# A change to a kernel

A Trainium2 kernel in raw Bass. Each change is traced through the code before it is run; then its result is given, and at the end why.

## The inputs

The reference program's inputs, by name, type and shape:

~~~text
x: float32 [64, 64, 256]
ctx_512: float32 [64, 64, 64]
L0_attn_Wq: float32 [256, 2048]
L0_attn_Wk: float32 [256, 2048]
L0_attn_Wv: float32 [256, 4096]
L0_attn_Wo: float32 [4096, 256]
L0_attn_Wa: float32 [256, 16]
L0_attn_Wb: float32 [256, 16]
L0_attn_qcw: float32 [2048, 4]
L0_attn_qcb: float32 [2048]
L0_attn_kcw: float32 [2048, 4]
L0_attn_kcb: float32 [2048]
L0_attn_vcw: float32 [4096, 4]
L0_attn_vcb: float32 [4096]
L0_ffn_w1: float32 [1024, 256]
L0_ffn_b1: float32 [1024]
L0_ffn_w2: float32 [256, 1024]
L0_ffn_b2: float32 [256]
~~~

## The kernel

This version passes the check below. Parts that the changes do not touch are left out, as marked.

~~~python
from contextlib import ExitStack
import numpy as np
import concourse.bass as bass
from concourse import mybir
ALU = mybir.AluOpType
ACT = mybir.ActivationFunctionType
F32 = mybir.dt.float32
F16 = mybir.dt.float16
AX_X = mybir.AxisListType.X
ds = bass.ds
P = 128
T = 64
E = 256
NB = 64
GT = 512
G = NB * T // GT
NP = GT // P
NH = 16
DK = 128
CD = 64
F = 1024
FB = F // P
WS = 64.0
# ... lines 24 to 32 left out
C_ID, C_LE, C_UTC, C_MQ = 0, 128, 256, 320
# ... lines 34 to 36 left out
def constants():
    c = np.zeros((P, NCST), np.float32)
    p = np.arange(P)[:, None]
# ... lines 40 to 46 stand in the diff
        for m in range(P):
            c[(half * 4 + m // 32) * D8 + m % D8, C_REP + 128 * half + m] = 1.0
    c[:, C_GM:C_GM + 4] = (p // D8) % 4 == np.arange(4)[None, :]
    return c
def build(nc, x, ctxT, ctxR, wall, wo, wab, cw, w1, b1, w2, b2, cst, out):
    ctx = ExitStack()
    with ctx:
        def sb(name, shape, dt=F32):
            return ctx.enter_context(nc.sbuf_tensor(name, shape, dt))
        def sem(name):
# ... lines 57 to 63 stand in the diff
        AB32 = sb("AB32", [P, 2, 32])
        ABH = sb("ABH", [P, 2, 32], F16)
        ABL = sb("ABL", [P, 2, 32], F16)
        W1 = sb("W1", [P, 2, F], F16)
        W2 = sb("W2", [P, FB, E], F16)
        B1 = sb("B1", [P, FB])
# ... lines 70 to 76 stand in the diff
        MV = sb("MV", [P, 2, NP, 2])
# ... lines 78 to 82 left out
        Y = sb("Y", [P, 4, GT])
        KQ = sb("KQ", [P, 2, 2, GT])
        SQ = sb("SQ", [P, GT])
        NEG = sb("NEG", [P, NP, BL])
        U0S = sb("U0S", [P, NP, T])
        M = sb("M", [P, 2, NP, T])
        KN = sb("KN", [P, 2, BL])
# ... lines 90 to 95 left out
        ONES = sb("ONES", [P, BL])
        VB = sb("VB", [P, 64, 2, 9])
        MX = sb("MX", [P, 2, 8])
        SMALL = sb("SMALL", [P, 8])
# ... lines 100 to 102 left out
        XHD = dram("XHD", [G, P, 4, GT], F16)
        EQD = dram("EQD", [G, P, NH, 256])
# ... lines 105 to 110 left out
        X1D = dram("X1D", [G, P, NP, E])
# ... lines 112 to 127 stand in the diff
        LP = scr(0, 1024).rearrange("p (j i) -> p j i", j=BL)
        LPD = scr(0, 1024 + BL + 1)[:, 0:BL * (BL + 1)].rearrange("p (j i) -> p j i", j=BL)[:, :, 0]
        LY = scr(1024, 1024).rearrange("p (j i) -> p j i", j=BL)
# ... lines 131 to 133 left out
        PGV = [scr(4096 + 512 * i, 512).rearrange("p (a k t) -> p a k t", a=NP, k=2) for i in range(2)]
        PGVF = [scr(4096 + 512 * i, 512) for i in range(2)]
        EN = [scr(5120 + 512 * i, 512).rearrange("p (l t) -> p l t", t=T) for i in range(2)]
        T1 = [scr(6144 + 512 * i, 512).rearrange("p (l t) -> p l t", t=T) for i in range(2)]
# ... lines 138 to 144 stand in the diff
        HH = WHF[:, 4096:6144].bitcast(F16).rearrange("p (f t) -> p f t", f=FB)
        HL = WHF[:, 6144:8192].bitcast(F16).rearrange("p (f t) -> p f t", f=FB)
        H = WOF[:, 0:4096].rearrange("p (f t) -> p f t", f=FB)
# ... lines 148 to 150 left out
        QT = [KQ[:, n] for n in range(2)]
        RS = U0S[:, 0, 0:32]
        OB = M[:, 0].rearrange("p a t -> p (a t)").rearrange("p (n d) -> p n d", d=D8)
        ident = CST[:, C_ID:C_ID + 128]
        BANK = [ctx.enter_context(nc.psum_tensor(f"PS{i}", [P, GT], F32)) for i in range(8)]
        PJ = BANK[0:4]
        CH, VWB = BANK[4], BANK[5]
        AC = BANK[6:8]
        psN = CH[:, 0:128].rearrange("p (a t) -> p a t", a=NP)
        psU = CH[:, 128:384].rearrange("p (a t) -> p a t", a=NP)
# ... lines 161 to 173 stand in the diff
        }
        names += " ".join(owned.values()).split()
        S = {n: sem(n) for n in names}
        LW = [S[f"ld_w{n}"] for n in range(4)]
# ... lines 178 to 180 left out
        def at(count):
            return count + 1
        def heads(h, per=1, more=0):
            g, off = h
            return g * (NH * per) + (off * per + more + 1)
# ... lines 186 to 197 left out
        def back(h, n=1):
            return (h[0], h[1] - n)
        def exists(h):
# ... lines 201 to 206 stand in the diff
            for h in range(2):
# ... lines 208 to 216 left out
        def _(sp):
# ... lines 218 to 225 left out
            for n in range(4):
                sp.dma_start(SCR[:, n * 2048:(n + 1) * 2048], wall[0][:, n * 2048:(n + 1) * 2048]).then_inc(LW[n], 16)
# ... lines 228 to 254 stand in the diff
                s = off % 2
                if after(k, 2):
                    sp.wait_ge(S["pg_done"], heads(back(k), 1))
# ... lines 258 to 352 left out
            def keep(g):
# ... lines 354 to 360 stand in the diff
            load_eq((0, 1))
            def step(v, k):
                ph = k[1] % 8
# ... lines 364 to 370 stand in the diff
                    if exists(v1):
# ... lines 372 to 374 left out
                    if v[1] % NH == 1 and after(v, NH):
# ... lines 376 to 381 stand in the diff
                if exists(k1) and after(k1, 2):
                    load_eq(k1)
                if ph == 1 and exists(back(k, 8)):
# ... lines 385 to 442 left out
        def _(pool):
# ... lines 444 to 448 left out
            pool.wait_ge(S["ld_const"], 80)
            for g in range(G):
                pool.wait_ge(S["ln_step"], at(g * 13 + 9))
# ... lines 452 to 463 stand in the diff
                pool.wait_ge(S["ld_lp"], batches(k, 64, 64))
                pool.wait_ge(S["ld_bl"], batches(k, 64, 64))
                pool.nop(nofuse=True)
                nc.gpsimd.tensor_scalar(KD[:, :], LPD, 1e-24, None, ALU.max).then_inc(S["lane"], 1)
# ... lines 468 to 470 left out
                nc.gpsimd.tensor_tensor(RI[:, :], KD[:, :], MHALF[:, :], ALU.pow).then_inc(S["lane"], 1)
# ... lines 472 to 475 left out
                nc.gpsimd.tensor_tensor(KNL[:, :], KD[:, :], RI[:, :], ALU.mult).then_inc(S["lane"], 1)
                done(5)
                nc.gpsimd.tensor_tensor(RI[:, :], RI[:, :], RI[:, :], ALU.mult).then_inc(S["lane"], 1)
                done(6)
                nc.gpsimd.tensor_tensor(RI[:, :], RI[:, :], BLN[:, :], ALU.mult).then_inc(S["lane"], 1)
                done(7)
                nc.gpsimd.tensor_tensor(LP, LP, RI[:, :][:, :, None].broadcast_to([P, BL, BL]), ALU.mult).then_inc(S["lane"], 1)
# ... lines 483 to 489 left out
                nc.gpsimd.tensor_tensor(LY[:, j + 1:BL, 0:m], LY[:, j + 1:BL, 0:m], t, ALU.subtract).then_inc(S["lane"], 1)
            def lanes_end(k):
                pool.wait_ge(S["lane"], batches(k, LANE_OPS, LANE_OPS - 3))
                nc.gpsimd.tensor_tensor(LY, LY, RI[:, :][:, :, None].broadcast_to([P, BL, BL]), ALU.mult).then_inc(S["lane"], 1)
                pool.wait_ge(S["ld_ql"], batches(k, 16, 16))
                pool.nop(nofuse=True)
                nc.gpsimd.tensor_scalar(QL[:, :], QL[:, :], 1e-24, None, ALU.max).then_inc(S["lane"], 1)
                pool.wait_ge(S["lane"], batches(k, LANE_OPS, LANE_OPS - 1))
                nc.gpsimd.tensor_tensor(QNL[:, :], QL[:, :], MHALF[:, :], ALU.pow).then_inc(S["lane"], 1)
# ... lines 499 to 501 left out
                nc.gpsimd.tensor_tensor(SQ[:, :], KQ[:, k[1] % 2, 1, :], KQ[:, k[1] % 2, 1, :], ALU.mult).then_inc(S["sq"], 1)
# ... lines 503 to 550 left out
                    nc.gpsimd.tensor_tensor(xv, xv, B2[:, :][:, None, :].broadcast_to([P, 2, E]), ALU.add).then_inc(S["b2_done"], 1)
# ... lines 552 to 556 left out
                    nc.gpsimd.tensor_copy(HH[:, f, :], H[:, f, :]).then_inc(S["hh_done"], 1)
# ... lines 558 to 568 left out
        def _(act):
            start_counts(act, "act")
# ... lines 571 to 578 stand in the diff
                    act.wait_ge(S[f"st_xh{s}"], at(16 * (g // 2)))
# ... lines 580 to 613 stand in the diff
                    act.wait_ge(S["gr_mm"], heads(back(k)))
                    act.wait_ge(S["sq"], heads(back(k)))
                A_.activation(KQ[:, k[1] % 2, 3 - b, :], Y[:, b, :], ACT.Silu).then_inc(S[f"silu{b}"], 1)
            def values(w, half):
                g, off = w
                kn = (off // 8) % 2
                act.wait_ge(S["vw_mm"], heads(w, 2, half + 1))
                act.wait_ge(S["out_mm"], heads(w))
                act.wait_ge(S[f"ld_kn{kn}"], groups(w, 64, 64))
                for i in range(2):
                    a = 2 * half + i
                    l = 4 * (off % 8) + a
                    ins = A_.activation(VW[:, a, :], VWB[:, E * i:E * i + E], ACT.Copy, scale=KN[:, kn, l:l + 1])
                ins.then_inc(S["vw_ev"], 1)
# ... lines 628 to 632 left out
            def query_sums(k):
                s = k[1] % 2
                act.wait_ge(S["qs_mm"], heads(k, 1, 1))
                act.wait_ge(S[f"st_qs{s}"], pairs(k, 16))
# ... lines 637 to 652 stand in the diff
                    query_sums(kq)
# ... lines 654 to 665 stand in the diff
                    act.wait_ge(S["tr_a"], at(2 * i + c + 1))
                    if i >= 2:
                        act.wait_ge(S["sc_mm"], at(8 * i - 8))
                    A_.activation(QT[i % 2][:, c, :], TRB[c][:, :], ACT.Copy).then_inc(S["qt_done"], 1)
            def ffn_rows(i):
# ... lines 671 to 677 stand in the diff
                    act.wait_ge(S["sub_done"], at(n + 1))
                    A_.activation(ES[n % 8], ES[n % 8], ACT.Exp, scale=float(D8) ** -0.5).then_inc(S["exp_done"], 1)
# ... lines 680 to 704 left out
        def _(dve):
# ... lines 706 to 708 left out
            V_.tensor_copy(ABH[:, :, :], AB32[:, :, :]).then_inc(S["conv_scaled"], 1)
            cwv = CW[:, :, :].rearrange("p h (b n) -> p (h b) n", n=5)[:, :, 0:4]
# ... lines 711 to 717 stand in the diff
                    V_.bn_stats(STT6[:, 0, p, :], src[:, p, :]).then_inc(S[done], 1)
            def norm_stats(done, n0):
# ... lines 720 to 725 left out
            def norm_apply(done, src, dst):
                for p in range(NP):
                    V_.tensor_scalar(dst[:, p, :], src[:, p, :], MV[:, 0, p, 0:1], RSTD[:, 0, p:p + 1], ALU.subtract, ALU.mult).then_inc(S[done], 1)
            def low_parts(g):
# ... lines 730 to 739 stand in the diff
                pair_stats("ln_step", 13 * g, XP[:, s])
                norm_stats("ln_step", 13 * g)
                if g:
                    low_parts(g - 1)
                dve.wait_ge(S["rstd"], at(g + 1))
# ... lines 745 to 764 stand in the diff
            V_.reciprocal(BEA.rearrange("p g h a -> p g a h"),
                          GEX[:, 1].rearrange("p (g a) h -> p g a h", a=NP)).then_inc(S["gate_v"], 1)
# ... lines 767 to 805 stand in the diff
                else:
                    dve.wait_ge(S[f"conv{b}"], heads(h, 3, m - 1))
                yv = Y[:, b, :].rearrange("p (n t) -> p n t", t=T)
                pv = PJ[b][:, :].rearrange("p (n t) -> p n t", t=T)
                cw0 = COEF[b]
                V_.scalar_tensor_tensor(yv[:, :, m:T], pv[:, :, 0:T - m], CW[:, h[1] % NH, cw0 + 3 - m:cw0 + 4 - m], yv[:, :, m:T],
                                        ALU.mult, ALU.add).then_inc(S[f"conv{b}"], 1)
            def state_product(v):
                u = (v[1] // 2) % 2
                l0 = 4 * (v[1] % 2)
# ... lines 816 to 822 stand in the diff
# ... lines 823 to 826 left out
            def residual(g):
                dve.wait_ge(S["out_mm"], at(g * NH + NH))
                dve.wait_ge(S["ld_xa"], at(g * 16 + 16))
                for n in range(2):
                    xv = XP[:, 0, 2 * n:2 * n + 2, :].rearrange("p a e -> p (a e)")
                    V_.tensor_tensor(xv, AC[n][:, :], xv, ALU.add).then_inc(S["xa_done"], 1)
            def step(v, k):
# ... lines 834 to 853 stand in the diff
# ... lines 854 to 893 left out
            def low_rows(i):
# ... lines 895 to 901 stand in the diff
                    V_.tensor_tensor(HL[:, f, :], H[:, f, :], HH[:, f, :], ALU.subtract).then_inc(S["hl_done"], 1)
# ... lines 903 to 941 left out
        def _(pe):
# ... lines 943 to 949 stand in the diff
                if g >= 2:
                    pe.wait_ge(S["xl_done"], at(2 * g - 2))
                for c in range(2):
                    for p in range(NP):
                        ins = nc.tensor.transpose(PJ[2 * s + c][:, P * p:P * p + P], XN[:, s, p, P * c:P * c + P], ident)
                    ins.then_inc(S["tr_done"], 1)
            def gates(g):
                s = g % 2
                pe.wait_ge(S["xl_done"], at(2 * g + 2))
# ... lines 959 to 991 stand in the diff
                n = 0
                w0 = (h[1] % NH) * 512 + WCOL[b]
                for c in range(2):
                    for wt, xi in ((WH, c), (WH, 2 + c), (WL, c)):
                        ins = mm(PJ[b][:, :], wt[:, c, w0:w0 + P], xb[:, xi, :], start=(n == 0), stop=(n == 5))
                        n += 1
# ... lines 998 to 1010 stand in the diff
                    pe.wait_ge(S["pg_done"], heads(back(k, 1)))
                if v is not None:
                    pe.wait_ge(S["m_done"], heads(v))
            def off_diagonal(v):
                u, s, l0 = (v[1] // 2) % 2, v[1] % 2, 4 * (v[1] % 2)
# ... lines 1016 to 1048 left out
            def outputs(w):
                g, off = w
                pe.wait_ge(S["vw_ev"], heads(w, 2, 2))
                pe.wait_ge(S["m_done"], heads(w, 1, 1))
                if off % NH == 0:
                    pe.wait_ge(S["xa_done"], groups(w, 2))
                pe.nop(nofuse=True)
                for a in range(NP):
                    for n in range(2):
                        b = slice(64 * n, 64 * n + 64)
                        ins = mm(AC[a // 2][b, E * (a % 2):E * (a % 2) + E], M[b, off % 2, a, :], VW[b, a, :],
                                 start=(off % NH == 0 and a % 2 == 0), stop=(off % NH == NH - 1), tile_position=(64 * n, 64 * n), skip_group_check=True)
                ins.then_inc(S["out_mm"], 1)
            def grams(v, k):
# ... lines 1063 to 1070 left out
                for a in range(NP):
                    for n in range(2):
                        c0 = P * a + 64 * n
# ... lines 1074 to 1086 stand in the diff
                if exists(back(k, 2)):
                    query_sums(back(k, 2))
                if exists(v):
# ... lines 1090 to 1104 stand in the diff
            pe.wait_ge(S["conv2"], at(3 * NHEADS))
# ... lines 1106 to 1112 stand in the diff
                for c in range(2):
                    for p in range(NP):
                        ins = nc.tensor.transpose(TRB[c][:, P * p:P * p + P], XN[:, side, p, P * c:P * c + P], ident)
# ... lines 1116 to 1160 left out
            def hidden(i, fs):
                for f in fs:
# ... lines 1163 to 1165 left out
                        pe.wait_ge(S["gelu_done"], at(FB * i + f - 1))
# ... lines 1167 to 1173 stand in the diff
                for f in fs:
# ... lines 1175 to 1177 left out
                    for p in range(NP):
                        for k, ht in enumerate((HH, HL)):
                            ins = mm(AC[p // 2][:, E * (p % 2):E * (p % 2) + E], ht[:, f, P * p:P * p + P], W2[:, f, :],
# ... lines 1181 to 1227 left out
    wk = a["L0_attn_Wk"].reshape(E, NH, DK)
    wv = a["L0_attn_Wv"].reshape(E, NH, 2 * DK)
    wall = _np.concatenate([wq, wk, wv], axis=2).reshape(2, P, NH * 512)
    wo = a["L0_attn_Wo"].reshape(2 * NH, P, E).transpose(1, 0, 2)
# ... lines 1232 to 1236 left out
    w1 = a["L0_ffn_w1"].T.reshape(2, P, F).transpose(1, 0, 2).reshape(P, 2 * F)
    w2 = a["L0_ffn_w2"].T.reshape(FB, P, E).transpose(1, 0, 2).reshape(P, FB * E)
# ... lines 1239 to 1252 left out
~~~

## The check

Each version is built for the chip and then run in the instruction-level simulator with its race detector on. The run must end, and the outputs must be finite and agree with the reference within bounds. A version can fail by a data race, a semaphore race, a deadlock, NaN or inf, wrong values, a read of memory that it has not written, or a refusal by the build. The simulator fills memory that was never written with NaN and refuses most reads of bytes that still belong to an earlier tile.

## Change 1, to the kernel above

~~~diff
--- before.py
+++ after.py
@@ -40,7 +40,7 @@
     q = np.arange(P)[None, :]
     s, j = p % T, np.arange(T)[None, :]
     c[:, C_ID:C_ID + 128] = p == q
-    c[:, C_LE:C_LE + 128] = ((p // T) == (q // T)) & (p >= q)
+    c[:, C_LE:C_LE + 128] = ((p // T) == (q // T)) & (p > q)
     c[:, C_UTC:C_UTC + 64] = s < j
     c[:, C_MQ:C_MQ + 64] = s <= j
     for half in range(2):
@@ -57,7 +57,7 @@
             return ctx.enter_context(nc.semaphore(name))
         WH = sb("WH", [P, 2, NH * 512], F16)
         WL = sb("WL", [P, 2, NH * 512], F16)
-        WO = sb("WO", [P, 2 * NH, E])
+        WOS = sb("WOS", [P, 2, 2 * NH, E], F16)
         SCR = sb("SCR", [P, 8192])
         CST = sb("CST", [P, NCST])
         CW = sb("CW", [P, NH, 20])
@@ -70,7 +70,9 @@
         B2 = sb("B2", [P, E])
         XP = sb("XP", [P, 2, NP, E])
         XN = sb("XN", [P, 2, NP, E])
-        XB = sb("XB", [P, 2, 4, GT + 1], F16)
+        XB = sb("XB", [P, 2, 4, GT], F16)
+        IDH = sb("IDH", [P, P], F16)
+        MASKN = sb("MASKN", [P, 8, T], F16)
         XV = sb("XV", [P, 4, GT], F16)
         XK = sb("XK", [P, 4, GT], F16)
         STT6 = sb("STT6", [P, 2, NP, 6])
@@ -112,16 +114,17 @@
         def scr(lo, n):
             return SCR[:, lo:lo + n]
         V = XN[:, 0].rearrange("p a e -> p (a e)").rearrange("p (b t) -> p b t", t=GT)
+        VHL = XN[:, 0].rearrange("p a e -> p (a e)").bitcast(F16).rearrange("p (k b t) -> p k b t", k=2, t=GT)
         VW = XN[:, 1]
         ZG = XV[:, :, :].rearrange("p c t -> p (c t)").bitcast(F32).rearrange("p (n h) -> p n h", h=32)
         XKF = XK[:, :, :].rearrange("p c t -> p (c t)").bitcast(F32)
-        LA = XKF[:, 0:512].rearrange("p (n h) -> p n h", h=NH)
+        LA = M[:, :, :, :].rearrange("p k a t -> p (k a t)").rearrange("p (n h) -> p n h", h=NH)
         BEA = XKF[:, 512:1024].rearrange("p (g h a) -> p g h a", g=G, a=NP)
         XVF = XV[:, :, :].rearrange("p c t -> p (c t)").bitcast(F32)
         WRAW = [KQ[:, :, :, :].rearrange("p s k t -> p (s k t)"), XP[:, :, :, :].rearrange("p s a e -> p (s a e)")]
-        EQB = [scr(4096 * i, 4096).rearrange("p (h a t) -> p h a t", h=NH, a=NP) for i in range(2)]
-        RHQ = [V.rearrange("p a (h t) -> p (a h) t", t=T), VW.rearrange("p a (h t) -> p (a h) t", t=T)]
-        TERN = Y[:, :, :].rearrange("p b t -> p (b t)")
+        EQB = [XN[:, i].rearrange("p a e -> p (a e)").rearrange("p (h t) -> p h t", t=T) for i in range(2)]
+        RHQ = [XB[:, i].rearrange("p c t -> p (c t)").bitcast(F32).rearrange("p (h t) -> p h t", t=T) for i in range(2)]
+        TERN = Y[:, 0:2, :].rearrange("p b t -> p (b t)")
         GEX = Y[:, 0:2, :].rearrange("p k (n h) -> p k n h", h=NH)
         LTA = Y[:, 2, :].rearrange("p (n h) -> p n h", h=NH)
         LTM = Y[:, 3, :].rearrange("p (n h) -> p n h", h=NH)
@@ -138,7 +141,7 @@
         EQM = [scr(7168 + 256 * i, 256) for i in range(2)]
         QS = [scr(7680 + 128 * i, 128) for i in range(2)]
         WHF, WLF = [w[:, :, :].rearrange("p c n -> p (c n)").bitcast(F32) for w in (WH, WL)]
-        WOF = WO[:, :, :].rearrange("p n e -> p (n e)")
+        WOF = WOS[:, :, :, :].rearrange("p k n e -> p (k n e)").bitcast(F32)
         KG = [f.rearrange("p (c b g t) -> p c b g t", c=2, b=8, g=4) for f in (scr(0, 4096), WLF[:, 0:4096])]
         ES = [WLF[:, 4096 + 512 * n:4608 + 512 * n] for n in range(8)]
         PT = [WHF[:, 512 * n:512 * n + 512].rearrange("p (q s) -> p q s", q=4) for n in range(8)]
@@ -161,13 +164,13 @@
         psQ = CH[:, 384:512]
         gram = CH[:, :].rearrange("p (a k t) -> p a k t", a=NP, k=2)
         SCB, TRB, PVB = BANK[0:2], BANK[2:4], BANK[4:6]
-        names = "ld_const ld_wo ld_w0 ld_w1 ld_w2 ld_w3 ld_tern w_split w_hi tern_sum tern_all tern_done zeroed conv_scaled".split()
+        names = "ld_const ld_w0 ld_w1 ld_w2 ld_w3 ld_tern ld_tern2 w_split w_hi tern_sum tern_all tern_done zeroed conv_scaled".split()
         owned = {
             "sync": """ld_x0 ld_x1 st_xh0 st_xh1 st_eq0 st_eq1 st_be ld_xv ld_xk ld_eq0 ld_eq1 ld_pv0 ld_pv1 ld_en0 ld_en1 ld_t0 ld_t1
                        ld_kn0 ld_kn1 st_pg0 st_pg1 st_qs0 st_qs1 ld_lp ld_bl ld_ql st_le ld_xa st_x1 ld_y0 ld_y1 ld_y2 ld_kg0 ld_kg1 ld_vt0 ld_vt1 st_out0 st_out1 st_out2""",
-            "pool": "rstd masked sq lane kg_zero vb_done rstd_a rstd_b hh_done b2_done",
+            "pool": "rstd sq lane kg_zero vb_done rstd_a rstd_b hh_done b2_done",
             "act": """xh_done gate_s dec_exp tap0 tap1 tap2 tap3 silu0 silu1 silu2 silu3 vw_ev n_ev qs_ev qt_done xh2 exp_done pt_done gelu_done""",
-            "dve": """ln_step xl_done z_done gate_v rhq_done conv0 conv1 conv2 conv3 m_done pg_done xa_done
+            "dve": """ln_step xl_done z_done gate_v rhq_done conv0 conv1 conv2 conv3 m_done vl_done pg_done xa_done
                       ln_a ln_b xl2 mx_done sub_done rs_done ob_done nrm_done hl_done x3_done zero_e""",
             "pe": """tr_done gate_mm dec_mm proj0 proj1 proj2 proj3 vw_mm nu_mm qs_mm h_mm out_mm gr_mm
                      tr_a tr_b sc_mm pt_mm pv_mm f1_mm f2_mm""",
@@ -201,6 +204,17 @@
             return h is not None and (not isinstance(h[0], int) or 0 <= h[0] * NH + h[1] < NHEADS)
         def after(h, n):
             return not isinstance(h[0], int) or h[0] * NH + h[1] >= n
+        DECB = [BANK[0:2], BANK[5:7]]
+        UNITS = G * NP
+        FIRST = NP
+        AT_STEP = [1] * 8 + [2] * 10 + [0, 0]
+        def units_of(v, k):
+            if v is not None:
+                return range(0)
+            n0 = FIRST + sum(AT_STEP[:k[1]])
+            return range(n0, n0 + AT_STEP[k[1]])
+        def begins(v):
+            return v is not None and isinstance(v[0], int) and v[0] * NH + v[1] == 0
         def schedule(eng, step):
             for k in range(NH + AHEAD):
                 step(None, (0, k))
@@ -228,27 +242,31 @@
             for g in range(G):
                 s = g % 2
                 sp.wait_ge(S["xl_done"], at(2 * g + 2))
-                sp.dma_start(XHD[g], XB[:, s, :, 0:GT]).then_inc(S[f"st_xh{s}"], 16)
+                sp.dma_start(XHD[g], XB[:, s, :, :]).then_inc(S[f"st_xh{s}"], 16)
                 if g + 2 < G:
                     sp.wait_ge(S["ln_step"], at(13 * g + 13))
                     sp.dma_start(XP[:, s], x[g + 2]).then_inc(S[f"ld_x{s}"], 16)
                 if g < 4:
                     sp.wait_ge(S["w_split"], g + 1)
                     sp.dma_start(SCR[:, g * 2048:(g + 1) * 2048], wall[1][:, g * 2048:(g + 1) * 2048]).then_inc(LW[g], 16)
+                if g >= 4:
+                    n = g - 4
+                    sp.wait_ge(S["w_split"], n + 5)
+                    sp.dma_start(SCR[:, n * 2048:(n + 1) * 2048], wo.rearrange("p n e -> p (n e)")[:, n * 2048:(n + 1) * 2048]).then_inc(LW[n], 16)
                 if g == 4:
-                    sp.dma_start(WRAW[0], w1).then_inc(S["ld_tern"], 16)
-                    sp.dma_start(WO[:, :, :], wo).then_inc(S["ld_wo"], 16)
+                    sp.dma_start(WRAW[0], w2).then_inc(S["ld_tern"], 16)
             sp.wait_ge(S["ln_step"], at(13 * G))
-            sp.dma_start(WRAW[1], w2).then_inc(S["ld_tern"], 16)
+            sp.dma_start(WRAW[1], w1).then_inc(S["ld_tern"], 16)
             sp.wait_ge(S["gate_v"], at(4))
             sp.dma_start(BED, BEA.rearrange("p g h a -> p (g h a)")).then_inc(S["st_be"], 16)
-            for g in range(G):
-                s = g % 2
-                sp.wait_ge(S["masked"], at(8 * g + 8))
-                sp.dma_start(EQD[g].rearrange("p h x -> p (h x)"), scr(4096 * s, 4096)).then_inc(S[f"st_eq{s}"], 16)
+            def store_eq(n):
+                g, p, s = n // NP, n % NP, n % 2
+                sp.wait_ge(S["dec_exp"], at(n + 1))
+                sp.dma_start(EQD[g].rearrange("p h (a t) -> p h a t", t=T)[:, :, p, :], EQB[s]).then_inc(S[f"st_eq{s}"], 16)
+            for n in range(FIRST):
+                store_eq(n)
             for s in range(2):
                 sp.wait_ge(S[f"st_xh{s}"], at(64))
-                sp.wait_ge(S[f"st_eq{s}"], at(64))
             sp.wait_ge(S["st_be"], at(16))
             def load_eq(k):
                 g, off = k
@@ -354,7 +372,11 @@
                 sp.wait_ge(S["xa_done"], at(g * 2 + 2))
                 sp.nop(nofuse=True)
                 sp.dma_start(X1D[ds(g, 1)].rearrange("o p n e -> (o p) n e"), XP[:, 0]).then_inc(S["st_x1"], 16)
+            def stored_eq(units):
+                for s in range(2):
+                    sp.wait_ge(S[f"st_eq{s}"], at(8 * units))
             sp.wait_ge(S["zero_e"], at(2))
+            stored_eq(NP)
             sp.dma_start(XK[:, :, :], XHD[0]).then_inc(S["ld_xk"], 16)
             sp.dma_start(XV[:, :, :], XHD[0]).then_inc(S["ld_xv"], 16)
             load_eq((0, 0))
@@ -364,7 +386,13 @@
                 if ph == 1 and exists(back(k, 17)):
                     sp.wait_ge(S["st_le"], batches(back(k, 17), 48, 48))
                     sp.nop(nofuse=True)
+                if v is None and k[1] == NH - 1:
+                    stored_eq(2 * NP)
+                if v is None and k[1] == 9:
+                    sp.wait_ge(S["tern_done"], 7)
+                    sp.dma_start(WRAW[1], w2).then_inc(S["ld_tern2"], 16)
                 if v is None and k[1] == NH + AHEAD - 1:
+                    stored_eq(UNITS)
                     load_values((0, 0))
                 if exists(v):
                     v1 = (v[0], v[1] + 1)
@@ -376,6 +404,10 @@
                         keep(v[0] + (v[1] // NH - 1))
                     if v[1] % NH == 2:
                         residual(v[0] + v[1] // NH)
+                if begins(v):
+                    sp.wait_ge(S["tern_done"], 11)
+                for n in units_of(v, k):
+                    store_eq(n)
                 if exists(back(k, 1)):
                     spill(back(k, 1))
                 k1 = (k[0], k[1] + 1)
@@ -452,12 +484,6 @@
                 nc.gpsimd.tensor_tensor(RSTD[:, 0], VE[:, 0], MHALF[:, 0:NP], ALU.pow).then_inc(S["rstd"], 1)
             pool.wait_ge(S["tern_sum"], 2)
             nc.gpsimd.partition_all_reduce(SMALL[:, 2:4], SMALL[:, 0:2], P, bass.bass_isa.ReduceOp.add).then_inc(S["tern_all"], 1)
-            for g in range(G):
-                for p in range(NP):
-                    for n in range(2):
-                        pool.wait_ge(S["dec_exp"], at(8 * g + 2 * p + n + 1))
-                        eq = EQB[g % 2][:, 8 * n:8 * n + 8, p, :]
-                        nc.gpsimd.tensor_tensor(eq, eq, CST[:, C_MQ:C_MQ + 64][:, None, :].broadcast_to([P, 8, T]), ALU.mult).then_inc(S["masked"], 1)
             def lanes_begin(k):
                 def done(n):
                     pool.wait_ge(S["lane"], batches(k, LANE_OPS, n))
@@ -571,8 +597,9 @@
             A_ = nc.scalar
             def split(n):
                 act.wait_ge(LW[n % 4], 16 * (n // 4 + 1))
-                A_.activation(WH[:, n // 4, (n % 4) * 2048:(n % 4 + 1) * 2048], SCR[:, (n % 4) * 2048:(n % 4 + 1) * 2048],
-                              ACT.Copy, scale=WS).then_inc(S["w_hi"], 1)
+                lo = (n % 4) * 2048
+                dst = WH[:, n // 4, lo:lo + 2048] if n < 8 else WOS[:, 0].rearrange("p n e -> p (n e)")[:, lo:lo + 2048]
+                A_.activation(dst, SCR[:, lo:lo + 2048], ACT.Copy, scale=WS).then_inc(S["w_hi"], 1)
             for g in range(G):
                 s = g % 2
                 if g >= 2:
@@ -580,34 +607,40 @@
                     act.wait_ge(S["gate_mm"], at(g - 1))
                 for c in range(2):
                     act.wait_ge(S["tr_done"], at(2 * g + c + 1))
-                    A_.activation(XB[:, s, c, 0:GT], PJ[2 * s + c][:, :], ACT.Copy).then_inc(S["xh_done"], 1)
+                    A_.activation(XB[:, s, c, :], PJ[2 * s + c][:, :], ACT.Copy).then_inc(S["xh_done"], 1)
                 split(g)
+            for n in range(8, 12):
+                split(n)
             act.wait_ge(S["z_done"], at(G))
             act.wait_ge(S["gate_v"], at(2))
             A_.activation(GEX[:, 0], LTA, ACT.Exp, scale=-1.0).then_inc(S["gate_s"], 1)
             A_.activation(GEX[:, 1], ZG[:, :, 16:32], ACT.Exp, scale=-1.0).then_inc(S["gate_s"], 1)
             act.wait_ge(S["gate_v"], at(3))
             A_.activation(LTA, GEX[:, 0], ACT.Ln).then_inc(S["gate_s"], 1)
-            for g in range(G):
-                if g >= 2:
-                    act.wait_ge(S[f"st_eq{g % 2}"], at(16 * (g // 2)))
-                else:
-                    act.wait_ge(S["w_split"], 8)
-                for p in range(NP):
-                    for n in range(2):
-                        act.wait_ge(S["dec_mm"], at(8 * g + 2 * p + n + 1))
-                        A_.activation(EQB[g % 2][:, 8 * n:8 * n + 8, p, :], PJ[2 * (p % 2) + n][:, :].rearrange("p (h t) -> p h t", h=8),
-                                      ACT.Exp).then_inc(S["dec_exp"], 1)
+            def exponents(n):
+                s = n % 2
+                act.wait_ge(S["dec_mm"], at(n + 1))
+                if n >= 2:
+                    act.wait_ge(S[f"st_eq{s}"], at(16 * (n // 2)))
+                for i in range(2):
+                    ins = A_.activation(EQB[s][:, 8 * i:8 * i + 8, :], DECB[s][i][:, :].rearrange("p (h t) -> p h t", h=8), ACT.Exp)
+                ins.then_inc(S["dec_exp"], 1)
+            for n in range(FIRST):
+                exponents(n)
             def tap(h, b):
                 act.wait_ge(S[f"proj{b}"], heads(h, 1, 1))
-                act.wait_ge(S[f"silu{b}"], heads(h))
+                if b < 2:
+                    act.wait_ge(S["vl_done"], heads(h, 2))
+                else:
+                    act.wait_ge(S[f"silu{b}"], heads(h))
                 cw0 = COEF[b]
                 A_.activation(Y[:, b, :], PJ[b][:, :], ACT.Identity, scale=CW[:, h[1] % NH, cw0 + 3:cw0 + 4],
                               bias=CW[:, h[1] % NH, cw0 + 4:cw0 + 5]).then_inc(S[f"tap{b}"], 1)
             def silu_v(v, b):
                 act.wait_ge(S[f"conv{b}"], heads(v, 3, 3))
                 act.wait_ge(S["vw_mm"], heads(v, 2))
-                A_.activation(V[:, b, :], Y[:, b, :], ACT.Silu).then_inc(S[f"silu{b}"], 1)
+                A_.activation(VHL[:, 0, b, :], Y[:, b, :], ACT.Silu)
+                A_.activation(Y[:, b, :], Y[:, b, :], ACT.Silu).then_inc(S[f"silu{b}"], 1)
             def silu_kq(k, b):
                 act.wait_ge(S[f"conv{b}"], heads(k, 3, 3))
                 if after(k, 2):
@@ -637,16 +670,18 @@
                 A_.activation(QS[s], psQ, ACT.Copy).then_inc(S["qs_ev"], 1)
             def step(v, k):
                 w, kp, kq = (None if v is None else back(v)), back(k), back(k, 2)
+                if begins(v):
+                    for s in range(2):
+                        act.wait_ge(S[f"st_eq{s}"], at(8 * UNITS))
+                    act.wait_ge(S["tern_done"], 11)
                 if exists(kp):
                     silu_kq(kp, 2)
+                if exists(v):
+                    tap(v, 0)
                 if exists(w):
                     values(w, 0)
-                if exists(v):
-                    tap(v, 0)
                 if exists(kp):
                     silu_kq(kp, 3)
-                if exists(w):
-                    values(w, 1)
                 if exists(v):
                     inverse_parts(v)
                 if exists(kq):
@@ -654,12 +689,19 @@
                 if exists(v):
                     tap(v, 1)
                     silu_v(v, 0)
+                if exists(w):
+                    values(w, 1)
                 if exists(k):
                     tap(k, 2)
                 if exists(v):
                     silu_v(v, 1)
+                units = units_of(v, k)
+                for n in units[:1]:
+                    exponents(n)
                 if exists(k):
                     tap(k, 3)
+                for n in units[1:]:
+                    exponents(n)
             schedule(act, step)
             def queries(i):
                 for c in range(2):
@@ -671,7 +713,7 @@
                 for c in range(2):
                     act.wait_ge(S["tr_b"], at(2 * i + c + 1))
                     act.wait_ge(S["f1_mm"], at(FB * i))
-                    A_.activation(XB[:, 0, c, 0:GT], TRB[c][:, :], ACT.Copy).then_inc(S["xh2"], 1)
+                    A_.activation(XB[:, 0, c, :], TRB[c][:, :], ACT.Copy).then_inc(S["xh2"], 1)
             def exponentials(i, u):
                 for j in range(2):
                     n = 16 * i + 2 * u + j
@@ -711,7 +753,9 @@
             V_.tensor_scalar(cwv, cwv, 1.0 / WS, None, ALU.mult).then_inc(S["conv_scaled"], 1)
             dve.wait_ge(S["conv_scaled"], 2)
             V_.tensor_tensor(ABL[:, :, :], AB32[:, :, :], ABH[:, :, :], ALU.subtract).then_inc(S["conv_scaled"], 1)
-            V_.memset(XB[:, :, :, GT:GT + 1], 0.0).then_inc(S["conv_scaled"], 1)
+            V_.tensor_copy(IDH[:, :], ident).then_inc(S["conv_scaled"], 1)
+            V_.tensor_scalar(MASKN[:, :, :], CST[:, C_MQ:C_MQ + 64][:, None, :].broadcast_to([P, 8, T]), 500.0, -500.0,
+                             ALU.mult, ALU.add).then_inc(S["conv_scaled"], 1)
             def pair_stats(done, n0, src):
                 dve.wait_ge(S[done], at(n0))
                 for p in range(NP):
@@ -730,10 +774,15 @@
                 s = g % 2
                 for c in range(2):
                     dve.wait_ge(S["xh_done"], at(2 * g + c + 1))
-                    V_.tensor_tensor(XB[:, s, 2 + c, 0:GT], PJ[2 * s + c][:, :], XB[:, s, c, 0:GT], ALU.subtract).then_inc(S["xl_done"], 1)
+                    V_.tensor_tensor(XB[:, s, 2 + c, :], PJ[2 * s + c][:, :], XB[:, s, c, :], ALU.subtract).then_inc(S["xl_done"], 1)
             def gates_in(g):
                 dve.wait_ge(S["gate_mm"], at(g + 1))
                 V_.tensor_copy(ZG[:, NP * g:NP * g + NP, :], BANK[4 + g % 2][:, 0:128].rearrange("p (a n) -> p a n", a=NP)).then_inc(S["z_done"], 1)
+            def split(n):
+                dve.wait_ge(S["w_hi"], n + 1)
+                sl = slice((n % 4) * 2048, (n % 4 + 1) * 2048)
+                hi, lo = (WH[:, n // 4, sl], WL[:, n // 4, sl]) if n < 8 else [WOS[:, k].rearrange("p n e -> p (n e)")[:, sl] for k in range(2)]
+                V_.scalar_tensor_tensor(lo, SCR[:, sl], WS, hi, ALU.mult, ALU.subtract).then_inc(S["w_split"], 1)
             for g in range(G):
                 s = g % 2
                 dve.wait_ge(S[f"ld_x{s}"], at(16 * (g // 2) + 16))
@@ -745,20 +794,19 @@
                 if g >= 2:
                     dve.wait_ge(S["tr_done"], at(2 * g - 2))
                 norm_apply("ln_step", XP[:, s], XN[:, s])
+                if g >= 2:
+                    gates_in(g - 2)
                 if g:
-                    gates_in(g - 1)
-                    n = g - 1
-                    dve.wait_ge(S["w_hi"], n + 1)
-                    sl = slice((n % 4) * 2048, (n % 4 + 1) * 2048)
-                    V_.scalar_tensor_tensor(WL[:, n // 4, sl], SCR[:, sl], WS, WH[:, n // 4, sl], ALU.mult, ALU.subtract).then_inc(S["w_split"], 1)
+                    split(g - 1)
             low_parts(G - 1)
+            gates_in(G - 2)
             gates_in(G - 1)
             dve.wait_ge(S["z_done"], at(G))
             za = ZG[:, :, 0:16]
             V_.scalar_tensor_tensor(LTA, za, -1.0, za, ALU.mult, ALU.max).then_inc(S["gate_v"], 1)
             V_.tensor_scalar(LTM, za, 0.0, None, ALU.min).then_inc(S["gate_v"], 1)
-            dve.wait_ge(S["w_hi"], 8)
-            V_.scalar_tensor_tensor(WL[:, 1, 6144:8192], SCR[:, 6144:8192], WS, WH[:, 1, 6144:8192], ALU.mult, ALU.subtract).then_inc(S["w_split"], 1)
+            for n in range(7, 12):
+                split(n)
             dve.wait_ge(S["gate_s"], at(2))
             V_.tensor_scalar(GEX, GEX, 1.0, None, ALU.add).then_inc(S["gate_v"], 1)
             dve.wait_ge(S["gate_v"], at(3))
@@ -767,39 +815,37 @@
             dve.wait_ge(S["gate_s"], at(3))
             V_.tensor_tensor(LA, LTM, LTA, ALU.subtract).then_inc(S["gate_v"], 1)
             dve.wait_ge(S["gate_v"], at(5))
-            def decay_rows(g, p):
-                n = NP * g + p
+            for s in range(2):
+                dve.wait_ge(S[f"st_xh{s}"], at(64))
+            def decay_rows(n):
                 if n >= 2:
-                    dve.wait_ge(S["dec_mm"], at(2 * n - 2))
-                V_.tensor_tensor(RHQ[p % 2], CST[:, C_UTC:C_UTC + 64][:, None, :].broadcast_to([P, NH, T]),
+                    dve.wait_ge(S["dec_mm"], at(n - 1))
+                V_.tensor_tensor(RHQ[n % 2], CST[:, C_MQ:C_MQ + 64][:, None, :].broadcast_to([P, NH, T]),
                                  LA[:, n, :][:, :, None].broadcast_to([P, NH, T]), ALU.mult).then_inc(S["rhq_done"], 1)
-            for p in range(NP):
-                decay_rows(0, p)
+            for n in range(FIRST + AT_STEP[0]):
+                decay_rows(n)
+            for u in range(2):
+                V_.memset(EN[u], 0.0).then_inc(S["zero_e"], 1)
             dve.wait_ge(S["ld_tern"], 32)
             for n in range(2):
-                V_.tensor_reduce(SMALL[:, n:n + 1], WRAW[n], AX_X, ALU.add, apply_absolute_value=True).then_inc(S["tern_sum"], 1)
-            for p in range(NP):
-                decay_rows(1, p)
-            dve.wait_ge(S["tern_all"], 1)
-            V_.tensor_scalar(SMALL[:, 4:6], SMALL[:, 2:4], 1.0 / (E * F), 1e-8, ALU.mult, ALU.max).then_inc(S["tern_done"], 1)
-            dve.wait_ge(S["tern_done"], 1)
-            V_.tensor_scalar(SMALL[:, 6:8], SMALL[:, 4:6], -0.5, None, ALU.mult).then_inc(S["tern_done"], 1)
-            V_.tensor_scalar(SMALL[:, 0:2], SMALL[:, 4:6], 0.5, None, ALU.mult).then_inc(S["tern_done"], 1)
-            dve.wait_ge(S["tern_done"], 3)
-            for g in range(2, G):
-                for p in range(NP):
-                    decay_rows(g, p)
-                if g in (3, 5):
-                    n = g // 2 - 1
-                    dst = (W1[:, :, :].rearrange("p c f -> p (c f)"), W2[:, :, :].rearrange("p f e -> p (f e)"))[n]
-                    dve.wait_ge(S["tern_done"], 3 + 2 * n)
-                    V_.tensor_scalar(TERN, WRAW[n], SMALL[:, 6 + n:7 + n], None, ALU.is_lt).then_inc(S["tern_done"], 1)
-                    dve.wait_ge(S["tern_done"], 4 + 2 * n)
-                    V_.scalar_tensor_tensor(dst, WRAW[n], SMALL[:, n:n + 1], TERN, ALU.is_gt, ALU.subtract).then_inc(S["tern_done"], 1)
-            dve.wait_ge(S["tern_done"], 7)
-            dve.wait_ge(S["st_eq1"], at(64))
-            for u in range(2):
-                V_.memset(EN[u], 0.0).then_inc(S["zero_e"], 1)
+                V_.tensor_reduce(SMALL[:, n:n + 1], WRAW[1 - n], AX_X, ALU.add, apply_absolute_value=True).then_inc(S["tern_sum"], 1)
+            def ternary_scales():
+                dve.wait_ge(S["tern_all"], 1)
+                V_.tensor_scalar(SMALL[:, 4:6], SMALL[:, 2:4], 1.0 / (E * F), 1e-8, ALU.mult, ALU.max).then_inc(S["tern_done"], 1)
+                dve.wait_ge(S["tern_done"], 1)
+                V_.tensor_scalar(SMALL[:, 6:8], SMALL[:, 4:6], -0.5, None, ALU.mult).then_inc(S["tern_done"], 1)
+                dve.wait_ge(S["tern_done"], 2)
+                V_.tensor_scalar(SMALL[:, 0:2], SMALL[:, 4:6], 0.5, None, ALU.mult).then_inc(S["tern_done"], 1)
+            def ternary(n, half):
+                dst = (W1[:, :, :].rearrange("p c f -> p (c f)"), W2[:, :, :].rearrange("p f e -> p (f e)"))[n]
+                cols = slice(1024 * half, 1024 * half + 1024)
+                m = 3 + 4 * n + 2 * half
+                if n:
+                    dve.wait_ge(S["ld_tern2"], 16)
+                dve.wait_ge(S["tern_done"], m)
+                V_.tensor_scalar(TERN, WRAW[1][:, cols], SMALL[:, 6 + n:7 + n], None, ALU.is_lt).then_inc(S["tern_done"], 1)
+                dve.wait_ge(S["tern_done"], m + 1)
+                V_.scalar_tensor_tensor(dst[:, cols], WRAW[1][:, cols], SMALL[:, n:n + 1], TERN, ALU.is_gt, ALU.subtract).then_inc(S["tern_done"], 1)
             def conv(h, b, m):
                 if m == 1:
                     dve.wait_ge(S[f"tap{b}"], heads(h, 1, 1))
@@ -816,7 +862,11 @@
                 dve.wait_ge(S["h_mm"], heads(v, 1, 1))
                 dve.wait_ge(S[f"ld_t{u}"], quads(v, 32, 32))
                 dve.wait_ge(S["out_mm"], heads(back(v)) if after(v, 2) else at(0))
-                V_.tensor_tensor(M[:, v[1] % 2], psU, T1[u][:, l0:l0 + 4, :], ALU.mult).then_inc(S["m_done"], 1)
+                V_.scalar_tensor_tensor(M[:, v[1] % 2], psU, 1.0 / WS, T1[u][:, l0:l0 + 4, :], ALU.mult, ALU.mult).then_inc(S["m_done"], 1)
+            def low_values(v, b):
+                dve.wait_ge(S[f"silu{b}"], heads(v, 1, 1))
+                dve.wait_ge(S["vw_mm"], heads(v, 2))
+                V_.tensor_tensor(VHL[:, 1, b, :], Y[:, b, :], VHL[:, 0, b, :], ALU.subtract).then_inc(S["vl_done"], 1)
             def decayed_grams(k):
                 s = k[1] % 2
                 dve.wait_ge(S["gr_mm"], heads(k, 1, 1))
@@ -834,20 +884,34 @@
                 if exists(v):
                     if v[1] % NH == 1 and after(v, NH):
                         residual(v[0] + (v[1] // NH - 1))
+                if exists(back(k)):
+                    for m in (1, 2, 3):
+                        conv(back(k), 3, m)
+                if exists(v):
                     for m in (1, 2, 3):
                         conv(v, 0, m)
                     conv(v, 1, 1)
                     conv(v, 1, 2)
                     state_product(v)
                     conv(v, 1, 3)
+                    low_values(v, 0)
                 if exists(k):
                     for m in (1, 2, 3):
                         conv(k, 2, m)
+                if exists(v):
+                    low_values(v, 1)
                 if exists(back(k)):
                     decayed_grams(back(k))
-                if exists(k):
-                    for m in (1, 2, 3):
-                        conv(k, 3, m)
+                if v is None:
+                    if k[1] + 1 < len(AT_STEP):
+                        for n in units_of(v, (k[0], k[1] + 1)):
+                            decay_rows(n)
+                    if k[1] == 2:
+                        ternary_scales()
+                    if k[1] in (3, 5):
+                        ternary(0, k[1] // 4)
+                    if k[1] in (15, 17):
+                        ternary(1, k[1] // 16)
             schedule(dve, step)
             residual(G - 1)
             def sums(i, side, ln, pairs):
@@ -895,7 +959,7 @@
                 for c in range(2):
                     dve.wait_ge(S["xh2"], at(2 * i + c + 1))
                     dve.wait_ge(S["f1_mm"], at(FB * i))
-                    V_.tensor_tensor(XB[:, 0, 2 + c, 0:GT], TRB[c][:, :], XB[:, 0, c, 0:GT], ALU.subtract).then_inc(S["xl2"], 1)
+                    V_.tensor_tensor(XB[:, 0, 2 + c, :], TRB[c][:, :], XB[:, 0, c, :], ALU.subtract).then_inc(S["xl2"], 1)
             def low_gelus(i, fs):
                 for f in fs:
                     dve.wait_ge(S["hh_done"], at(FB * i + f + 1))
@@ -943,7 +1007,7 @@
             start_counts(pe, "pe")
             mm = nc.tensor.matmul
             pe.wait_ge(S["ld_const"], 80)
-            pe.wait_ge(S["conv_scaled"], 4)
+            pe.wait_ge(S["conv_scaled"], 5)
             def transposes(g):
                 s = g % 2
                 pe.wait_ge(S["ln_step"], at(13 * g + 13))
@@ -959,33 +1023,31 @@
                 if g >= 2:
                     pe.wait_ge(S["z_done"], at(g - 1))
                 for p in range(NP):
-                    for n in range(2):
-                        k = 0
-                        for c in range(2):
-                            for xi, wt in ((c, ABH), (2 + c, ABH), (c, ABL)):
-                                o = P * p + 1 - n
-                                ins = mm(BANK[4 + s][:, 32 * p + 16 * n:32 * p + 16 * n + 16], XB[:, s, xi, o:o + P], wt[:, c, 16 * n:16 * n + 16],
-                                         start=(k == 0), stop=(k == 5))
-                                k += 1
+                    k = 0
+                    for c in range(2):
+                        for xi, wt in ((c, ABH), (2 + c, ABH), (c, ABL)):
+                            ins = mm(BANK[4 + s][:, 32 * p:32 * p + 32], XB[:, s, xi, P * p:P * p + P], wt[:, c, :],
+                                     start=(k == 0), stop=(k == 5))
+                            k += 1
                 ins.then_inc(S["gate_mm"], 1)
             for g in range(G):
                 transposes(g)
                 if g:
                     gates(g - 1)
             gates(G - 1)
-            for g in range(G):
-                for p in range(NP):
-                    n0 = NP * g + p
-                    pe.wait_ge(S["rhq_done"], at(n0 + 1))
-                    if n0 >= 2:
-                        pe.wait_ge(S["dec_exp"], at(2 * n0 - 2))
-                    for n in range(2):
-                        mm(PJ[2 * (p % 2) + n][:, :], CST[:, C_LE:C_LE + 128], RHQ[p % 2][:, 8 * n:8 * n + 8, :].rearrange("p a t -> p (a t)"),
-                           start=True, stop=True).then_inc(S["dec_mm"], 1)
-            pe.wait_ge(S["w_split"], 8)
-            pe.wait_ge(S["ld_wo"], 16)
+            def decays(n):
+                pe.wait_ge(S["rhq_done"], at(n + 1))
+                if n >= 2:
+                    pe.wait_ge(S["dec_exp"], at(n - 1))
+                for i in range(2):
+                    mm(DECB[n % 2][i][:, :], CST[:, C_LE:C_LE + 128], RHQ[n % 2][:, 8 * i:8 * i + 8, :].rearrange("p a t -> p (a t)"),
+                       start=True, stop=False)
+                    ins = mm(DECB[n % 2][i][:, :], IDH[:, :], MASKN[:, :, :].rearrange("p h t -> p (h t)"), start=False, stop=True)
+                ins.then_inc(S["dec_mm"], 1)
+            for n in range(FIRST):
+                decays(n)
+            pe.wait_ge(S["w_split"], 12)
             pe.wait_ge(S["zeroed"], 2)
-            pe.wait_ge(S["dec_exp"], at(8 * G))
             def project(h, b, xb, loaded):
                 pe.wait_ge(S[loaded], groups(h, 16, 16))
                 pe.wait_ge(S[f"conv{b}"], heads(h, 3))
@@ -998,13 +1060,16 @@
                 ins.then_inc(S[f"proj{b}"], 1)
             def values(w, half):
                 if half == 0:
-                    pe.wait_ge(S["silu0"], heads(w, 1, 1))
-                    pe.wait_ge(S["silu1"], heads(w, 1, 1))
+                    pe.wait_ge(S["vl_done"], heads(w, 2, 2))
                 pe.wait_ge(S["vw_ev"], heads(w, 2, half))
                 for i in range(2):
                     a = 2 * half + i
+                    t = 0
                     for n in range(2):
-                        ins = mm(VWB[:, E * i:E * i + E], V[:, n, P * a:P * a + P], WO[:, 2 * (w[1] % NH) + n, :], start=(n == 0), stop=(n == 1))
+                        for vk, wk in ((0, 0), (0, 1), (1, 0)):
+                            ins = mm(VWB[:, E * i:E * i + E], VHL[:, vk, n, P * a:P * a + P], WOS[:, wk, 2 * (w[1] % NH) + n, :],
+                                     start=(t == 0), stop=(t == 5))
+                            t += 1
                 ins.then_inc(S["vw_mm"], 1)
             def chain_free(v, k):
                 if exists(back(k, 2)):
@@ -1074,13 +1139,14 @@
                         ins = mm(gram[64 * n:64 * n + 64, a], KQ[:, s, 0, c0:c0 + 64], KQ[:, s, :, c0:c0 + 64], start=True, stop=True)
                 ins.then_inc(S["gr_mm"], 1)
             def step(v, k):
+                if begins(v):
+                    pe.wait_ge(S["dec_exp"], at(UNITS))
+                units = units_of(v, k)
                 w = None if v is None else back(v)
-                if exists(w):
-                    values(w, 0)
                 if exists(v):
                     project(v, 0, XV, "ld_xv")
                 if exists(w):
-                    values(w, 1)
+                    values(w, 0)
                 chain_free(v, k)
                 if exists(v):
                     off_diagonal(v)
@@ -1090,15 +1156,21 @@
                     diagonal(v)
                     project(v, 1, XV, "ld_xv")
                 if exists(w):
-                    outputs(w)
+                    values(w, 1)
                 if exists(v):
                     correction(v, k)
                 if exists(k):
                     project(k, 2, XK, "ld_xk")
+                for n in units[:1]:
+                    decays(n)
+                if exists(w):
+                    outputs(w)
                 if exists(back(k)):
                     grams(v, k)
                 if exists(k):
                     project(k, 3, XK, "ld_xk")
+                for n in units[1:]:
+                    decays(n)
             schedule(pe, step)
             pe.wait_ge(S["conv0"], at(3 * NHEADS))
             pe.wait_ge(S["conv1"], at(3 * NHEADS))
@@ -1106,7 +1178,7 @@
             pe.wait_ge(S["conv3"], at(3 * NHEADS))
             pe.wait_ge(S["m_done"], at(NHEADS))
             pe.wait_ge(S["xa_done"], at(2 * G))
-            pe.wait_ge(S["tern_done"], 7)
+            pe.wait_ge(S["tern_done"], 11)
             pe.wait_ge(S["vw_ev"], at(2 * NHEADS))
             def rows_transposed(i, side, ln, done):
                 pe.wait_ge(S[ln], at(13 * i + 13))
@@ -1167,7 +1239,7 @@
                     k = 0
                     for c in range(2):
                         for xi in (c, 2 + c):
-                            ins = mm(TRB[f % 2][:, :], W1[:, c, P * f:P * f + P], XB[:, 0, xi, 0:GT], start=(k == 0), stop=(k == 3))
+                            ins = mm(TRB[f % 2][:, :], W1[:, c, P * f:P * f + P], XB[:, 0, xi, :], start=(k == 0), stop=(k == 3))
                             k += 1
                     ins.then_inc(S["f1_mm"], 1)
             def summed(i, fs):
~~~

### Trace

1. The diff, in order:
 - `C_LE` becomes `p > q`.
 - `WO` fp32 becomes `WOS` [P,2,32,256] F16. `XB` loses a column. `IDH` and `MASKN` are new.
 - `VHL` is an F16 view of XN[:,0]. `LA` moves to M, `EQB` to XN, `RHQ` to XB, `TERN` shrinks to Y[:,0:2]. `WOF` is a bitcast of WOS.
 - Semaphores: `ld_wo` and `masked` go; `ld_tern2` and `vl_done` come.
 - `DECB`, `UNITS`, `FIRST`, `AT_STEP`, `units_of` and `begins` are new.
 - Sync: wo goes through SCR, w1 and w2 swap places, `store_eq` and `stored_eq` spread over steps, w2 is loaded again.
 - Pool: masking removed.
 - ACT: twelve splits, `exponents`, two writes in `silu_v`, new step order.
 - DVE: `IDH`, `MASKN`, `split`, `decay_rows(n)`, `ternary` halves, `low_values`, 1/WS in `state_product`.
 - PE: unshifted gates, `decays`, six-term `values`, new order and final waits.

2. Decay arithmetic. The old gate columns 0:16 read XB at `P*p+1`, so row s held the gate of s+1, and the sum over q<=s<t gave la[q+1..t]. The new form has `p > q` against C_MQ `s <= j`, which sums la over q<p<=t. Same numbers, and the extra XB column is no longer needed. MASKN is 0 where s<=j and -500 elsewhere. IDH passes row q unchanged, and exp(-500) is zero in fp32. This replaces the Pool mask. -500 is exact in F16. Other users of C_LE, if any, are left out.

3. Is the mask matmul legal? The fp32 matmul has `start=True, stop=False`, and the F16 one `start=False, stop=True` on the same 512 columns. One output is one bank, and all its bits are set by the first, so it accumulates, as the Trainium skill's PSUM page states. PE waits `conv_scaled` 5: ABH, cwv, ABL, IDH and MASKN make five.

4. Views. `EQB` is 1024 words = 16*64. `RHQ`: 4*512 F16 = 1024 words. `LA`: 2*4*64 = 512 = 32*16. `VHL`: 2*2*512 F16 = 1024 words. `TERN`: 1024, matching `cols`. WOS has 2*32*256*2 = 32768 bytes, as WO had. IDH adds 256 bytes, MASKN 1024, and XB gives back 16. The full SBUF total cannot be formed, since several allocations are left out; growth is about 1.25 KiB.

5. Splits. Sync at g=4..7 waits `w_split` n+5. n=0 needs split(4), in DVE trip g=5, whose x[5] was sent at g=3. n=3 needs 8, split(7), after the DVE loop. ACT split(8) waits LW[0]>=48: three loads of 16. Does split(11) wait on something behind it? Sync at g=7 needs only split(7); DVE reaches that without ACT's gate exponentials. PE waits `w_split` 12. Each LW load is issued after the previous one was consumed, so no two loads share a count.

6. Gate buffers. DVE runs `gates_in(g-2)` in the loop, then G-2 and G-1. PE `gates(g)` waits `z_done` at(g-1), which is gates_in(g-2). After PE transposes(g) comes gates(g-1), needing gates_in(g-3). No cycle. RHQ overwrites XB only after st_xh at(64) and all z_done, so both the store and the gate matmuls have finished.

7. Unit counts. G=8, NP=4, UNITS=32. FIRST 4 + 8*1 + 10*2 = 32. DVE prepares units 0..4 first, then those of step k+1. First: unit 4 waits dec_mm at(3), met by PE units 0..2. Middle, step 8: units 12, 13; exponents(12) waits st_eq0 at(96), six even stores 0..10, the last at step 6. Last, step 17: units 30, 31; exponents(31) waits at(240) on st_eq1, fifteen odd stores, up to 29 at step 16. Sync places `store_eq` before `spill`, so it does not wait on that step's `pg_done`. AT_STEP has 20 entries; AHEAD's definition is left out.

8. EQD readers. `stored_eq(NP)` waits 8*4=32 on each parity: two stores. At k=15, 64 covers units 0..7, group 1, before load_eq of head 16. At the last prologue step 256 covers all sixteen stores of each parity. ACT at `begins(v)` waits the same before VHL and VW overwrite XN.

9. Banks. DECB uses 0,1 and 5,6, while the prologue heads use 2,3 and 4. PE at `begins(v)` waits dec_exp UNITS before project into bank 0; bank 5 is next written by values, later. decays(n) waits dec_exp at(n-1), unit n-2 of the same pair. ACT increments on its second activation; the Trainium skill calls its queue strict FIFO.

10. Ternary. tern_done: scales 1,2,3; n=0 waits 3,4,5,6 and ends at 7; n=1 runs 7..11. Steps 3,5 give halves 0,1 by `//4`; 15,17 give 0,1 by `//16`. The reload of XP waits 7, and `ld_tern2` 16 guards its reader. Means: `WRAW[1 - n]` gives w1 at index 0, w2 at index 1, agreeing with `SMALL[:, n]`. Does KQ get overwritten while w2 is being reduced? `silu_kq` waits on conv2, which the DVE issues after the reduce. Y[:,0:2] is idle until ACT's wait for 11. Sync waits 11 before XP is reused.

11. LA in M: last read at step 16, for step 17. The first `state_product` needs h_mm, and PE passed dec_exp 32 before it, so those reads ended. XK is loaded after zero_e and st_be, past BEA's store.

12. Values path. DVE `low_values` waits `silu{b}` and writes VHL[:,1]; PE `values(w,0)` waits vl_done heads(w,2,2). Tap(v,0) waits vl_done heads(v,2), both halves of the head before, so Y is not replaced early. `silu_v` waits vw_mm heads(v,2), so VHL's readers are through. VW is 64 times too large through WOS; M carries 1/WS, so outputs cancel it.

13. Cycle test on one steady step. PE: project(v,0), values(w,0), chain, project(v,1), values(w,1), correction, project(k,2), outputs, grams, project(k,3). ACT: tap(v,0), values(w,0) free vw_ev for PE values(w,1); tap(v,1), silu_v(v,0) waits that; values(w,1) precedes outputs. DVE: conv 3 of back(k) first, feeding silu_kq(kp,3) and project(k,3); state_product waits correction's h_mm, which does not need silu_v(v,0). low_values(v,1) waits silu1 behind tap(k,2), whose project is reached by then. Residual waits out_mm from the previous step; outputs for the new group waits it. No cycle in the printed lines.

14. One open ordering: in `silu_v` the first activation reads Y[:,b] and the second rewrites it with no wait between. `tap` does wait on ACT's own silu semaphore before rewriting Y, so is a wait needed here? ACT is strict FIFO and the second's writes follow its own reads, element by element, behind the first's stream. The Trainium skill warns of same-engine read-after-write; it does not describe a failure for this write-after-read. The pair produces no stale operand, yet how the race detector treats it is not stated. This remains the main doubt.

15. Weighing. Counts, layouts, banks and arithmetic agree, and loads are ordered. The riskiest new access is XN shared by EQB, VHL and VW, closed by `act.wait_ge(S[f"st_eq{s}"], at(8 * UNITS))`. Residual doubt lies in step 14 and in unseen space and loop lines. The forecast is a pass.

Verdict before the run: it passes the check (chance of passing: 71 in 100).

### Result

The version passed the check. It also gave the right result on a Trainium2 chip.

## Why change 1 passed

A near version deadlocked:

~~~text
DeadlockException: Deadlock detected!
simulate(): machine quiescent with 6 timeline(s) still parked — deadlock:
  The program has branches, so an instruction said to be still to come may never run.
  Core 0: SP is stuck at I-170 (DMACopy, kernel.py:265): dec_exp (Sem164) is 5 and must be >= 6. Everything found on this core that adds to it has run; ACT I-4011 (Activation, kernel.py:626) is the last in program order.
  Core 0: PE is stuck at I-11734 (EventSemaphore, just before kernel.py:1077): pg_done (Sem192) is 3 and must be >= 4. DVE I-7670 (TensorTensor, kernel.py:869) would add 1, but comes 1 instruction after I-7669, where DVE is stuck; 45 more instructions would add to it.
[cut]
~~~

From that version to this one:

~~~diff
--- before.py
+++ after.py
@@ -389,5 +389,5 @@
                 if v is None and k[1] == NH - 1:
                     stored_eq(2 * NP)
-                if v is None and k[1] == 11:
+                if v is None and k[1] == 9:
                     sp.wait_ge(S["tern_done"], 7)
                     sp.dma_start(WRAW[1], w2).then_inc(S["ld_tern2"], 16)
@@ -674,4 +674,5 @@
                     for s in range(2):
                         act.wait_ge(S[f"st_eq{s}"], at(8 * UNITS))
+                    act.wait_ge(S["tern_done"], 11)
                 if exists(kp):
                     silu_kq(kp, 2)
@@ -695,6 +696,11 @@
                 if exists(v):
                     silu_v(v, 1)
+                units = units_of(v, k)
+                for n in units[:1]:
+                    exponents(n)
                 if exists(k):
                     tap(k, 3)
+                for n in units[1:]:
+                    exponents(n)
             schedule(act, step)
             def queries(i):
@@ -897,4 +903,14 @@
                 if exists(back(k)):
                     decayed_grams(back(k))
+                if v is None:
+                    if k[1] + 1 < len(AT_STEP):
+                        for n in units_of(v, (k[0], k[1] + 1)):
+                            decay_rows(n)
+                    if k[1] == 2:
+                        ternary_scales()
+                    if k[1] in (3, 5):
+                        ternary(0, k[1] // 4)
+                    if k[1] in (15, 17):
+                        ternary(1, k[1] // 16)
             schedule(dve, step)
             residual(G - 1)
@@ -1146,4 +1162,6 @@
                 if exists(k):
                     project(k, 2, XK, "ld_xk")
+                for n in units[:1]:
+                    decays(n)
                 if exists(w):
                     outputs(w)
@@ -1152,4 +1170,6 @@
                 if exists(k):
                     project(k, 3, XK, "ld_xk")
+                for n in units[1:]:
+                    decays(n)
             schedule(pe, step)
             pe.wait_ge(S["conv0"], at(3 * NHEADS))
~~~

The easiest break is a prologue counter that the other queues expect but no queue advances. SP issues `store_eq(n)` inside `step`, and each call waits `S["dec_exp"], at(n + 1)`. `FIRST` is 4, so after the early `exponents(n)` calls the semaphore reads 5. `store_eq(4)`, in step 0, needs 6.

Here ACT supplies it with `for n in units[:1]: exponents(n)`. That needs PE's `decays(n)`, which needs DVE's `decay_rows(n)`; DVE has already prepared unit 4 through `range(FIRST + AT_STEP[0])` and makes each later unit one step ahead. Four early units, eight steps of one and ten steps of two give 32, which is `UNITS`.

The near version lacked these in-step calls on ACT, PE and DVE. Its message shows exactly this: SP stuck with `dec_exp` "is 5 and must be >= 6", and everything found that adds to it already run. PE's wait on `pg_done`, behind a stuck DVE, is likely downstream of SP's halt. The same version also lacked the `ternary` calls that advance `tern_done`; its run stopped before showing that effect.

The rule, from the code and the message, is that a wait is met only if enough issued increments exist. The chip result was right as well.

The trace in hindsight. Step 7 decided it: it matched units across DVE, PE, ACT and SP, and its 4 + 8 + 20 = 32 recounts correctly. Step 10's `tern_done` total of 11 also holds.

Step 14 is false where it says "`tap` does wait on ACT's own silu semaphore before rewriting Y". For the buffers discussed, `b < 2`, it waits `S["vl_done"], heads(h, 2)`, and only `vl_done`'s producer waits on `silu{b}`. Its open doubt about two ACT activations on Y is settled for the detector by the pass, and the chip run also gave the right result.

Step 13 tested a steady step only, and its link from correction to `h_mm` rested on left-out lines. The open space and AHEAD doubts are settled by the pass.

To carry over. When setup work is spread over the steps of several engine queues, count each unit's increments on every producer queue against the first wait, the last wait and the total, including the steps before the main loop begins.
